# A change to a kernel

A Trainium2 kernel in raw Bass. Each change is traced through the code before it is run; then its result is given, and at the end why.

## The inputs

The reference program's inputs, by name, type and shape:

~~~text
x: float32 [32, 128, 256]
ctx_1024: float32 [32, 128, 256]
L0_ffn_Wr: float32 [256, 8]
L0_ffn_rb: float32 [8]
L0_ffn_W1: float32 [8, 256, 512]
L0_ffn_W2: float32 [8, 512, 256]
L0_ffn_W3: float32 [8, 256, 512]
L0_ffn_Ws1: float32 [256, 512]
L0_ffn_Ws2: float32 [512, 256]
L0_ffn_Ws3: float32 [256, 512]
L1_xattn_w_cq: float32 [256]
L1_xattn_b_cq: float32 []
L1_xattn_w_c: float32 [256]
L1_xattn_b_c: float32 []
L1_xattn_w_q: float32 [256]
L1_xattn_b_q: float32 []
L1_xattn_W_l: float32 [256, 1024]
L1_xattn_b_l: float32 [256]
L1_ffn_W_exp: float32 [256, 1024]
L1_ffn_b_exp: float32 [1024]
L1_ffn_up_weights: float32 [10, 512, 2, 2]
L1_ffn_up_bias: float32 [1024]
L1_ffn_down_weights: float32 [10, 512, 2, 2]
L1_ffn_W_con: float32 [1024, 256]
L1_ffn_b_con: float32 [256]
L1_ffn_down_bias: float32 [256]
~~~

## The kernel

This version passes the check below. Parts that the changes do not touch are left out, as marked.

~~~python
import concourse.bass as bass
from concourse import mybir
from contextlib import ExitStack
F32 = mybir.dt.float32
F16 = mybir.dt.float16
BF16 = mybir.dt.bfloat16
I32 = mybir.dt.int32
ALU = mybir.AluOpType
ACT = mybir.ActivationFunctionType
AX = mybir.AxisListType
MASK_AT, GATE_AT, SLOTS_AT, ROUTED_AT = 16, 22, 42, 48
P = 128
D = 256
C = D // P
EPS = 1e-5
HI, LO = 0, 1
PARTS = ((HI, HI), (HI, LO), (LO, HI))
PS = 4096.0
XS = 64.0
# ... lines 20 to 38 left out
def build_program(nc, x, ctx_in, Wr, rb, W1, W2, W3, Ws1, Ws2, Ws3, w_cq, b_cq, w_c, b_c, w_q, b_q,
                  WlT, b_l, WexpT, b_exp, up_w, up_bias, dn_w, W_con, b_con, dn_bias, out):
    NB = x.shape[0]
    E = W1.shape[0]
# ... lines 43 to 49 left out
    TOPK = 2
    NT = NB * TOPK + E
    NE = (NB * TOPK * P + E * (P - 1)) // P
# ... lines 53 to 55 left out
    sem = lambda name: ctx.enter_context(nc.semaphore(name))
    sems = lambda name, n: [sem(f"{name}{i}") for i in range(n)]
    per = lambda name, shape, dt=F32: ctx.enter_context(nc.sbuf_tensor(name, shape, dt))
# ... lines 59 to 67 left out
    with ctx:
        ident = per("ident", [P, P])
        mhalf = per("mhalf", [P, 1])
        epsc = per("epsc", [P, 1])
        spare = per("spare", [1, 3, 32])
        ones = per("ones", [P, P])
        logits = per("logits", [P, NB, E])
        gate = per("gate", [P, TOPK, NB])
        slot = per("slot", [P, TOPK, NB], I32)
        tile_expert = per("tile_expert", [1, NT], I32)
        wm = per("wm", [P, 3, E, 2, C * H], F16)
        first = per("first", [P, 2, D])
        shared = ctx.enter_context(ExitStack())
        per = lambda name, shape, dt=F32, scope=shared: scope.enter_context(nc.sbuf_tensor(name, shape, dt))
        stage = per("stage", [P, 4, C * H])
# ... lines 83 to 88 stand in the diff
            if eng is nc.vector:
                eng.memset(spare[:, 0, turn[0]:turn[0] + 1], 0.0)
            elif eng is nc.scalar:
                eng.copy(spare[:, 2, turn[0]:turn[0] + 1], ones[0:1, 0:1])
            else:
                eng.tensor_tensor(out=spare[:, 1, turn[0]:turn[0] + 1], in0=ones[0:1, 0:1], in1=ones[0:1, 0:1], op=ALU.mult)
# ... lines 95 to 99 left out
        s_first = sem("s_first")
        with ExitStack() as ph:
            sb = lambda name, shape, dt=F32: ph.enter_context(nc.sbuf_tensor(name, shape, dt))
            ps_ = lambda name, shape, dt=F32: ph.enter_context(nc.psum_tensor(name, shape, dt))
# ... lines 104 to 108 left out
            qs = sb("qs", [P, 2, NH, 4, DH], F16)
            ks = sb("ks", [P, 2, NH, 4, DH], F16)
            qT = sb("qT1", [P, 2, HH, P], F16)
            kT = sb("kT1", [P, 2, HH, P], F16)
            nmx = sb("nmx", [P, 2, 2, P // 2], BF16)
            mT = sb("mT", [P, 2, P], BF16)
            pT = sb("pT", [P, 2, 2, HP2, P])
# ... lines 116 to 124 stand in the diff
            st2 = sb("st2", [P, 4, 6])
            mv2 = sb("mv2", [P, 4, 2])
# ... lines 127 to 133 stand in the diff
            selb = sb("selb", [P, HP2, P], BF16)
            S = ps_("S", [P, 2, HP2, P])
# ... lines 136 to 141 left out
            s_wr, s_k0, s_kf = sem("s_wr"), sem("s_k0"), sem("s_kf")
            s_lx = sems("s_lx", NX)
            s_mv1, s_rs1, s_xn, s_qh, s_ql = (sem(n) for n in ("s_mv1", "s_rs1", "s_xn", "s_qh", "s_ql"))
            s_kv = sem("s_kv")
            s_tq, s_tk, s_eq, s_ek = (sem(n) for n in ("s_tq", "s_tk", "s_eq", "s_ek"))
# ... lines 147 to 152 left out
            s_x1st, s_h1st, s_h1Tst = sems("s_x1st", 2), sems("s_h1st", 2), sems("s_h1Tst", 2)
            CONSTS = 11
            heads = lambda a: a.rearrange("p (h d) -> p h d", h=NH)
            with nc.Block() as block:
                @block.sync
                def _(sp):
# ... lines 159 to 178 left out
                    for t in range(NB + 1):
                        load(t + 6)
                        if t == 6:
                            for j in range(2):
                                sp.wait_ge(s_x1st[j], 16)
                                sp.wait_ge(s_h1Tst[j], 16)
# ... lines 185 to 187 left out
                        if t < NB:
                            fill(t)
                            sp.wait_ge(s_x1, t + 1)
                            sp.dma_start(x1_d[t, :, :], x1[:, t % 2, :]).then_inc(s_x1st[t % 2], 16)
                        if t >= 1:
                            sp.wait_ge(s_h1, t)
                            sp.dma_start(h1_d[t - 1, :, :], h1[:, (t - 1) % 2, :]).then_inc(s_h1st[(t - 1) % 2], 16)
                            sp.wait_ge(s_h1l, t)
                            sp.dma_start(h1T_d[t - 1, :, :], hr[:, (t - 1) % 2, :, :, :]).then_inc(s_h1Tst[(t - 1) % 2], 16)
# ... lines 197 to 206 stand in the diff
                    G.memset(mhalf[:, :], -0.5).then_inc(s_c, 1)
                    G.memset(epsc[:, :], EPS).then_inc(s_c, 1)
                    G.memset(ones[:, :], 1.0).then_inc(s_c, 1)
                    G.memset(ident[:, :], 1.0).then_inc(s_k0, 1)
                    pool.wait_ge(s_k0, 1)
                    G.affine_select(out=ident[:, :], in_=ident[:, :], compare_op=ALU.is_equal, fill=0.0,
                                    base=0, pattern=[[-1, P]], channel_multiplier=1).then_inc(s_k0, 1)
                    def selectors():
                        for g in range(2):
                            rows = slice(g * P // 2, (g + 1) * P // 2)
                            pool.wait_ge(s_kf, 1)
                            pool.wait_ge(s_rs1, 4)
                            pool.wait_ge(s_k0, 2 + g)
                            G.affine_select(out=self_[rows, :, :], in_=self_[rows, :, :], compare_op=ALU.is_equal,
                                            fill=0.0, base=0, pattern=[[-1, HP2], [0, P]],
                                            channel_multiplier=1).then_inc(s_k0, 1)
                    pool.wait_ge(s_c, CONSTS)
                    def rstd(t, s_mv, s_rs, mv, rs):
                        if 0 <= t < NB:
                            k = t % 4
                            pool.wait_ge(s_mv, 2 * t + 2)
                            G.tensor_tensor(out=rs[:, k, 0:1], in0=mv[:, k, 1:2], in1=epsc[:, :], op=ALU.add).then_inc(s_rs, 1)
                            pool.wait_ge(s_rs, 2 * t + 1)
                            G.tensor_tensor(out=rs[:, k, 1:2], in0=rs[:, k, 0:1], in1=mhalf[:, :],
                                            op=ALU.pow).then_inc(s_rs, 1)
                    one = ones[:, 0:1].unsqueeze(1).broadcast_to([P, NH, DH])
                    one2 = ones[:, 0:1].unsqueeze(1).unsqueeze(1).broadcast_to([P, NH, 2, DH])
# ... lines 234 to 246 stand in the diff
                                            op=ALU.mult).then_inc(s_kv, 1)
                            pool.wait_ge(s_kv, 3 * t + 1)
                            G.tensor_tensor(out=ks[:, t % 2, :, 1, :], in0=heads(cb[:, t % NC, :]),
                                            in1=ks[:, t % 2, :, 0, :], op=ALU.subtract).then_inc(s_kv, 1)
                    def query_rest(t):
                        if 0 <= t < NB:
                            pool.wait_ge(s_qh, t + 1)
                            G.tensor_tensor(out=qs[:, t % 2, :, 2, :], in0=heads(xn[:, t % 2, :]),
                                            in1=qs[:, t % 2, :, 0, :], op=ALU.subtract).then_inc(s_ql, 1)
                    for t in range(-4, NB + 1):
                        rstd(t - 1, s_mv2, s_rs2, mv2, rs2)
# ... lines 258 to 264 stand in the diff
                            selectors()
                            pool.wait_ge(s_k0, 4)
# ... lines 267 to 273 stand in the diff
                    V.memset(va[:, :, :, DH + 1:2 * DH], 0.0).then_inc(s_c, 1)
                    V.memset(nmx[:, :, :, :], 0.0).then_inc(s_c, 1)
                    V.memset(zeros[:, :, :], 0.0).then_inc(s_c, 1)
                    dve.wait_ge(s_k0, 2)
                    V.tensor_copy(identh[:, :], ident[:, :]).then_inc(s_c, 1)
                    V.tensor_copy(identb[:, :], ident[:, :]).then_inc(s_c, 1)
                    def stats(t, src, st, mv, s_mv):
                        k = t % 4
                        V.bn_stats(st[:, k, :], src).then_inc(s_mv, 1)
                        dve.wait_ge(s_mv, 2 * t + 1)
                        V.bn_aggr(mv[:, k, :], st[:, k, :]).then_inc(s_mv, 1)
                    def input_stats(t):
                        if 0 <= t < NB:
                            dve.wait_ge(s_lx[t % NX], 32 * (t // NX + 1))
                            if t >= 4:
                                dve.wait_ge(s_xn, t - 3)
                            stats(t, xb[:, t % NX, :], st1, mv1, s_mv1)
# ... lines 291 to 313 left out
                    def attended(t):
                        if 0 <= t < NB:
# ... lines 316 to 323 left out
                            V.tensor_tensor(x1[:, t % 2, :], x1[:, t % 2, :], xb[:, t % NX, :], ALU.add).then_inc(s_x1, 1)
                            dve.wait_ge(s_x1, t + 1)
                            stats(t, x1[:, t % 2, :], st2, mv2, s_mv2)
                    def router(t):
                        if 0 <= t < NB:
                            dve.wait_ge(s_lg, t + 1)
                            V.tensor_scalar(logits[:, t, :], Ml, 1.0 / (16.0 * XS * WS), None, ALU.mult).then_inc(s_lc1, 1)
                    def second_rest(t):
                        if 0 <= t < NB:
                            dve.wait_ge(s_h1e, t + 1)
                            V.scalar_tensor_tensor(hr[:, t % 2, LO, :, :], Mv, XS, hr[:, t % 2, HI, :, :], ALU.mult,
                                                   ALU.subtract).then_inc(s_h1l, 1)
                    def router_weights():
                        dve.wait_ge(s_wr, 17)
                        V.scalar_tensor_tensor(wrp[:, LO, :, :], wr[:, :, :], WS, wrp[:, HI, :, :], ALU.mult,
                                               ALU.subtract).then_inc(s_wr, 1)
# ... lines 340 to 347 stand in the diff
                            selector()
# ... lines 349 to 354 left out
                        input_stats(t + 5)
# ... lines 356 to 362 left out
                def _(act):
                    A = nc.scalar
# ... lines 365 to 382 left out
                    def shift(t, h):
                        if 0 <= t < NB:
# ... lines 385 to 387 left out
                            A.copy(mT[:, h, :], TM).then_inc(s_em[h], 1)
                    def turned_values(t):
                        if 0 <= t < NB:
                            act.wait_ge(s_pv, 2 * t + 2)
                            A.copy(oT[:, :, :], O[:, :, :]).then_inc(s_oe, 1)
                    def second_rows(t):
                        if 0 <= t < NB:
                            act.wait_ge(s_h1t, t + 1)
                            if t >= 2:
                                act.wait_ge(s_h1Tst[t % 2], 16 * (t // 2))
                                act.wait_ge(s_lg, t - 1)
                            A.mul(hr[:, t % 2, HI, :, :], Mv, XS).then_inc(s_h1e, 1)
                    def query_high(t):
                        if 0 <= t < NB:
                            act.wait_ge(s_xn, t + 1)
                            if t >= 2:
# ... lines 404 to 409 stand in the diff
                            act.wait_ge(s_wr, 16)
                            A.mul(wrp[:, HI, :, :], wr[:, :, :], WS).then_inc(s_wr, 1)
# ... lines 412 to 427 left out
                def _(pe):
# ... lines 429 to 450 left out
                    def scores(t, h):
                        if 0 <= t < NB:
# ... lines 453 to 456 left out
                            for j in range(HP2):
                                for g in range(2):
                                    rows = slice(g * P // 2, (g + 1) * P // 2)
# ... lines 460 to 475 left out
                    def scores_turned(t, h):
                        if 0 <= t < NB:
# ... lines 478 to 482 left out
                            for j in range(HP2):
                                for g in range(2):
                                    rows = slice(g * P // 2, (g + 1) * P // 2)
                                    MM(ST[:, g, j, :], kT[rows, t % 2, HP2 * h + j, :], qT[rows, t % 2, HP2 * h + j, :],
                                       start=True, stop=False)
                                for g in range(2):
                                    rows = slice(g * P // 2, (g + 1) * P // 2)
# ... lines 490 to 547 left out
        with ExitStack() as ph:
# ... lines 549 to 585 left out
            s_xh3, s_fh, s_fl, s_wh, s_wl = (sem(n) for n in ("s_xh3", "s_fh", "s_fl", "s_wh", "s_wl"))
            s_ast, s_scat = sems("s_ast", 2), sems("s_scat", 4)
            NP = NB // 2
            onp = stage_on(NP)
# ... lines 590 to 595 left out
            with nc.Block() as block:
                @block.sync
                def _(sp):
# ... lines 599 to 604 left out
                    sp.dma_start(rbb[:, :], rb.rearrange("(o e) -> o e", o=1).broadcast_to([P, E])).then_inc(s_rb, 16)
                    for t in range(-4, NP + 1):
                        for n in split(t + 2):
                            weight(n)
# ... lines 609 to 614 stand in the diff
                        if t == NP - 1:
                            for k in range(4):
                                sp.wait_ge(s_scat[k], 64 * (NP // 4))
                            for i in range(2):
                                sp.dma_start(first[:, i, :], xs_d[i * P:(i + 1) * P, :]).then_inc(s_first, 16)
                        if 0 <= t < NP:
                            sp.wait_ge(s_ad, 2 * t + 2)
                            sp.dma_start(pairs(acc_d, t), ao[:, t % 2, :, :]).then_inc(s_ast[t % 2], 16)
                        if 0 <= t + 3 < NP:
# ... lines 624 to 632 stand in the diff
                        if t < NP:
                            pe.wait_ge(*loaded(t))
                            rows = hq if t == 0 else hp[:, t % 4, :, :, :, :]
# ... lines 636 to 690 left out
                def _(dve):
# ... lines 692 to 696 left out
                    TT, TS, RED = nc.vector.tensor_tensor, nc.vector.tensor_scalar, nc.vector.tensor_reduce
# ... lines 698 to 760 left out
                    def mul(t, h):
                        if t < NP:
                            dve.wait_ge(s_sl, 2 * t + h + 1)
                            if t >= 1:
                                dve.wait_ge(s_fh, 2 * t - 1 + h)
                                dve.wait_ge(s_fl, 2 * t - 1 + h)
                            nc.vector.scalar_tensor_tensor(hf[:, h, :, :], U[h][:, :, :], ES / (XS * WS),
                                                           sg[:, h, :, :], ALU.mult, ALU.mult).then_inc(s_ml, 1)
# ... lines 769 to 773 left out
                    def add(t, j):
                        if t >= 0:
# ... lines 776 to 778 left out
                            rows = xr[:, t % 4, :, :] if t else xq
# ... lines 780 to 830 left out
        per = lambda name, shape, dt=F32: ctx.enter_context(nc.sbuf_tensor(name, shape, dt))
# ... lines 832 to 849 left out
        with ExitStack() as ph:
# ... lines 851 to 875 left out
            s_yst = sems("s_yst", 2)
# ... lines 877 to 883 left out
            with nc.Block() as block:
                @block.sync
                def _(sp):
                    as_col = lambda a: a.rearrange("(c p) -> p c", p=P)
                    as_rows = lambda a, n: a.rearrange("(o d) -> o d", o=1).broadcast_to([P, n])
# ... lines 889 to 894 left out
                    for t in range(-2, NE + 1):
# ... lines 896 to 901 stand in the diff
                        if t + 4 < NE:
                            if t >= 2:
                                sp.wait_ge(s_xt, t + 1)
                            sp.dma_start(xe[:, t % 4, :], xs_d[(t + 4) * P:(t + 5) * P, :]).then_inc(s_xe[t % 4], 16)
# ... lines 906 to 913 stand in the diff
                        if t < NE:
                            if t < 2:
                                pe.wait_ge(s_first, 32)
                            else:
                                pe.wait_ge(s_xe[t % 4], 16 * ((t - 2) // 4 + 1))
                            rows = first[:, t, :] if t < 2 else xe[:, t % 4, :]
# ... lines 920 to 997 left out
                def _(dve):
                    STT = nc.vector.scalar_tensor_tensor
# ... lines 1000 to 1042 left out
                def _(pool):
# ... lines 1044 to 1056 left out
                    TT = nc.gpsimd.tensor_tensor
# ... lines 1058 to 1066 left out
                    def rotate(a, b, w, flip, t):
# ... lines 1068 to 1073 left out
                        TT(out=a, in0=t[0], in1=t[1], op=ALU.add).then_inc(s_bo, 1)
                        count[0] += 1
                        link(TT(out=b, in0=t[2], in1=t[3], op=ALU.add))
                    def between_blocks(mat, width, j, i):
                        st = 2 ** i
                        for q in range(FC // 2):
                            a = q // st * 2 * st + q % st
                            rotate(mat[:, a, :], mat[:, a + st, :],
# ... lines 1082 to 1087 stand in the diff
                        link(TT(out=bdiag[:, j, :].rearrange("p (b n) -> p b n", n=P),
                                in0=ident[:, :].unsqueeze(1).broadcast_to([P, FC, P]),
                                in1=ones[:, :].unsqueeze(1).broadcast_to([P, FC, P]), op=ALU.mult))
# ... lines 1091 to 1126 left out
                    TT(out=blb[:, :], in0=blb[:, :], in1=bl3[:, :], op=ALU.subtract).then_inc(s_b5, 1)
# ... lines 1128 to 1134 left out
                    TT(out=blb[64:P, :], in0=blb[64:P, :], in1=bl3[64:P, :], op=ALU.subtract).then_inc(s_b5, 1)
                    pool.wait_ge(s_b5, 12)
                    TT(out=bl3[64:P, :], in0=blb[64:P, :], in1=one[64:P, :], op=ALU.mult).then_inc(s_b5, 1)
# ... lines 1138 to 1144 stand in the diff
            yg = sb("yg", [P, 2, 2, TOPK, D])
            x2 = sb("x2", [P, 4, 2, D])
# ... lines 1147 to 1170 left out
            Tc, Tq = ps_("Tc", [P, C, 2, P]), ps_("Tq", [P, C, 2, P])
# ... lines 1172 to 1174 left out
            s_yg, s_x3st = sems("s_yg", 2), sems("s_x3st", 2)
            s_y1, s_x2, s_st5, s_mv5, s_ve5, s_rs5, s_c5, s_tp5 = (
                sem(f"s5_{n}") for n in ("y1", "x2", "st", "mv", "ve", "rs", "c5", "tp"))
            s_cw, s_qT, s_cT, s_S, s_nm, s_m5, s_pa, s_pr, s_pn, s_A, s_aT, s_U, s_uT, s_vT = (
# ... lines 1179 to 1189 left out
            with nc.Block() as block:
                @block.sync
                def _(sp):
                    for i in range(-4, NP + 2):
# ... lines 1194 to 1200 left out
                            sp.dma_start(cx[:, p % 3, :, :], pair(ctx_in, p)).then_inc(s_cx[p % 3], 16)
                        p = i - 2
# ... lines 1203 to 1215 stand in the diff
                            if p >= 2:
                                pool.wait_ge(s_x2, p - 1)
# ... lines 1218 to 1224 left out
                        if 0 <= p < NP:
                            pool.wait_ge(s_mv5, 2 * p + 2)
                            nc.gpsimd.tensor_tensor(out=rs5[:, p % 2, :, 0:1], in0=mv5[:, p % 2, :, 1:2],
                                                    in1=epsc[:, :].unsqueeze(1).broadcast_to([P, 2, 1]),
                                                    op=ALU.add).then_inc(s_ve5, 1)
                            pool.wait_ge(s_ve5, p + 1)
                            if p >= 2:
                                pool.wait_ge(s_c5, 2 * p - 2)
# ... lines 1233 to 1246 stand in the diff
                    RED, REC = nc.vector.tensor_reduce, nc.vector.reciprocal
# ... lines 1248 to 1253 left out
                    link(TS(wexp[:, 0, :], wmax[:, 2:4].bitcast(I32), EXP, None, ALU.logical_shift_right))
# ... lines 1255 to 1348 left out
                    for i in range(-2, NP + 2):
# ... lines 1350 to 1358 left out
                        if i == -1:
                            for k in range(2):
# ... lines 1361 to 1372 stand in the diff
                    for i in range(FC):
                        c, n = i * 2 // FC, i * 2 % FC * P
                        act.wait_ge(s_wt6, i + 1)
                        nc.scalar.mul(wup[:, c, HI, n:n + 2 * P], Z5[i % 2][:, 0, :],
# ... lines 1377 to 1419 left out
                    def gathered(p):
                        if 0 <= p < NP:
# ... lines 1422 to 1425 left out
                            for j in range(2):
                                nc.scalar.activation(be[:, p % 2, j, :], M5[:, j, :], ACT.Exp, bias=gm5[:, p % 2, j:j + 1],
                                                     accum_out=bs5[:, p % 2, j:j + 1]).then_inc(s_be, 1)
                    for i in range(-2, NP + 1):
                        weights(i)
                        attention(i)
                        scaled(i + 1)
# ... lines 1433 to 1442 stand in the diff
                        c, b = i * 2 // FC, i * 2 % FC
                        if i >= 2:
                            pe.wait_ge(s_we6, i - 1)
                        for j in range(2):
                            last = nc.tensor.transpose(Z5[i % 2][:, 0, j * P:(j + 1) * P],
                                                       wut[:, b + j, c * P:(c + 1) * P], ident[:, :])
# ... lines 1449 to 1530 left out
                    for i in range(-1, NP + 1):
# ... lines 1532 to 1534 left out
                        project_v(i - 1)
# ... lines 1536 to 1548 stand in the diff
            bo6 = sb("bo6", [P, 3, D])
            T6 = [ph.enter_context(nc.psum_tensor(f"T6{i}", [P, C, P], F32)) for i in range(2)]
            H6 = [ph.enter_context(nc.psum_tensor(f"H6{i}", [P, 2 * P], F32)) for i in range(4)]
            Y6 = [ph.enter_context(nc.psum_tensor(f"Y6{i}", [P, D], F32)) for i in range(2)]
            s_b6, BASE_B = s_kf, 2
# ... lines 1554 to 1559 stand in the diff
            s_x6h, BASE_X = s_xh3, 0
            s_gh, s_gl, BASE_G = s_fh, s_fl, 2 * NP
            RANGE6 = (-4, NP + 1, 4, NP - 4, 4)
            with nc.Block() as block:
                @block.sync
                def _(sp):
# ... lines 1566 to 1571 stand in the diff
                                         ).then_inc(s_l6[k], 16)
                        if isinstance(t, int) and t == -2:
                            sp.dma_start(bo6[:, 0, :], as_rows(b_con)).then_inc(s_w6, 16)
                            sp.dma_start(bo6[:, 1, :], as_rows(dn_bias)).then_inc(s_w6, 16)
                        if onp(t):
                            sp.wait_ge(s_o6, 2 * t + 2 + BASE_1)
# ... lines 1578 to 1600 left out
                def _(dve):
                    def stats(t, a):
                        if onp(t):
# ... lines 1604 to 1606 left out
                            for j in range(2):
                                dve.wait_ge(s_mv6, 4 * t + 1 + j + BASE_2)
                                take_wait(nc.vector)
                                nc.vector.bn_aggr(mv6[:, a, j, :], st6[:, a, j, :]).then_inc(s_mv6, 1)
                    def finish(t, a, j):
                        if onp(t):
                            dve.wait_ge(s_y6, 2 * t + 1 + j + BASE_2)
# ... lines 1614 to 1616 left out
                            nc.vector.scalar_tensor_tensor(o6[:, a % 2, j, :], Y6[j][:, :], wdesc[:, 1:2],
                                                           x6[:, a, j, :], ALU.mult, ALU.add).then_inc(s_a6, 1)
                            dve.wait_ge(s_a6, 2 * t + 1 + j + BASE_1)
                            nc.vector.tensor_tensor(o6[:, a % 2, j, :], o6[:, a % 2, j, :], bo6[:, 2, :],
                                                    ALU.add).then_inc(s_o6, 1)
                    def body(t, k):
# ... lines 1623 to 1644 stand in the diff
                                nc.vector.scalar_tensor_tensor(
                                    g6[:, k % 2, LO, 2 * q:2 * q + 2, :], gf[:, q, :, :], GS,
                                    g6[:, k % 2, HI, 2 * q:2 * q + 2, :], ALU.mult, ALU.subtract).then_inc(s_gl, 1)
                            if q == 1:
                                finish(t - 1, (k - 1) % 4, 0)
                                if not (whole(t) and t < 0):
                                    stats(t + 2, (k + 2) % 4)
                        finish(t - 1, (k - 1) % 4, 1)
                        if whole(t) and t == -1:
                            stats(1, 1)
# ... lines 1655 to 1669 stand in the diff
                                    act.wait_ge(s_h6, FC * t + b + 1 + BASE_2)
                                    act.wait_ge(s_gl, FC // 2 * (t - 1) + q + 1 + BASE_G)
                                    nc.scalar.activation(gf[:, q, j, :], H6[b % 4][:, :], ACT.Gelu, bias=bup[:, b:b + 1],
                                                         scale=wdesc[:, 0:1]).then_inc(s_g6, 1)
                                act.wait_ge(s_g6, FC * t + 2 * q + 2 + BASE_2)
                                if due(2 * t - 2):
                                    act.wait_ge(s_y6, 2 * t - 2 + BASE_2)
                                nc.scalar.mul(g6[:, k % 2, HI, 2 * q:2 * q + 2, :], gf[:, q, :, :], GS).then_inc(s_gh, 1)
                    steps(act, *RANGE6, body)
# ... lines 1679 to 1685 stand in the diff
                            for j in range(2):
                                for c in range(C):
                                    last = nc.tensor.transpose(T6[j][:, c, :], n6[:, k % 2, j, c * P:(c + 1) * P], ident[:, :])
                                last.then_inc(s_t6, 1)
                    def up(t, k, b):
                        if onp(t):
                            pe.wait_ge(s_e6, 2 * t + 2 + BASE_2)
                            if due(FC * t + b - 3):
                                pe.wait_ge(s_g6, FC * t + b - 3 + BASE_2)
# ... lines 1695 to 1701 stand in the diff
                        if onp(t):
                            pe.wait_ge(s_gl, FC // 2 * (t + 1) + BASE_G)
                            if due(2 * t - 1 + j):
                                pe.wait_ge(s_a6, 2 * t - 1 + j + BASE_1)
                            for i, (xp, wp) in enumerate(PARTS):
                                for b in range(FC // 2):
                                    last = nc.tensor.matmul(
                                        Y6[j][:, :], g6[:, k % 2, xp, half * FC // 2 + b, j * P:(j + 1) * P],
# ... lines 1710 to 1752 left out
~~~

## The check

Each version is built for the chip and then run in the instruction-level simulator with its race detector on. The run must end, and the outputs must be finite and agree with the reference within bounds. A version can fail by a data race, a semaphore race, a deadlock, NaN or inf, wrong values, a read of memory that it has not written, or a refusal by the build. The simulator fills memory that was never written with NaN and refuses most reads of bytes that still belong to an earlier tile. The race detector takes semaphore waits and drains, with what follows from them, as order. Queue order serves between TensorE's matmuls and transposes, except in the row-tile case below; on another engine it does not order a compute instruction's write after an earlier compute instruction's read, whatever the distance. It also counts as data races, when nothing orders them, two engines on one PSUM bank and 32-partition quadrant, reads included; two matmuls from different row tiles of one tiling mode into one bank and quadrant; and two Pool instructions in which different Q7 cores both read or both write the same 16 partitions, the cores being counted from each operand's start partition. A wait on an engine's compute instruction covers its earlier compute instructions. Most reads of SBUF or PSUM bytes last written under another tensor's name are refused, padding included.

## Change 1, to the kernel above

~~~diff
--- before.py
+++ after.py
@@ -83,6 +83,10 @@
         wsm = per("wsm", [P, 3, 2, C * H], F16)
         hq = per("hq", [P, 2, 2, C, P], F16)
         xq = per("xq", [P, 2, D])
+        x1 = per("x1", [P, 2, D])
+        h1 = per("h1", [P, 2, D])
+        hr = per("hr", [P, 2, 2, C, P], F16)
+        zeros = per("zeros", [P, 2, D])
         turn = [0]
         def take_wait(eng):
             turn[0] = (turn[0] + 1) % 32
@@ -116,9 +120,6 @@
             va = sb("va", [P, DEEP, NH, 2 * DH])
             oT = sb("oT", [P, HP2, P])
             rec = sb("rec", [P, 2, NH, 1])
-            x1 = sb("x1", [P, 2, D])
-            h1 = sb("h1", [P, 2, D])
-            hr = sb("hr", [P, 2, 2, C, P], F16)
             st1 = sb("st1", [P, 4, 6])
             mv1 = sb("mv1", [P, 4, 2])
             rs1 = sb("rs1", [P, 4, 2])
@@ -127,7 +128,6 @@
             rs2 = sb("rs2", [P, 4, 2])
             wr = sb("wr", [P, C, E])
             wrp = sb("wrp", [P, 2, C, E], F16)
-            zeros = sb("zeros", [P, 2, D])
             identh = sb("identh", [P, P], F16)
             identb = sb("identb", [P, P], BF16)
             self_ = sb("self", [P, HP2, P])
@@ -197,10 +197,6 @@
                     for i in range(NB, NT // 2):
                         sp.dma_start(xs_d[2 * P * i:2 * P * (i + 1), :].rearrange("(a p) d -> p a d", p=P),
                                      zeros[:, :, :]).then_inc(s_zero, 16)
-                    for j in range(2):
-                        sp.wait_ge(s_x1st[j], 16 * (NB // 2))
-                        sp.wait_ge(s_h1st[j], 16 * (NB // 2))
-                        sp.wait_ge(s_h1Tst[j], 16 * (NB // 2))
                 @block.gpsimd
                 def _(pool):
                     G = nc.gpsimd
@@ -234,13 +230,14 @@
                     def keys(t):
                         if 0 <= t < NB:
                             pool.wait_ge(s_lx[t % NX], 32 * (t // NX + 1))
-                            if t >= 1:
-                                pool.wait_ge(s_xn, t + 1)
+                            pool.wait_ge(s_xn, t + 1)
                             if t >= 2:
                                 pool.wait_ge(s_tk, 2 * t - 2)
                             G.tensor_tensor(out=ks[:, t % 2, :, 0:3:2, :],
                                             in0=heads(cb[:, t % NC, :]).unsqueeze(2).broadcast_to([P, NH, 2, DH]),
                                             in1=one2, op=ALU.mult).then_inc(s_kv, 1)
+                            if t == 0:
+                                query_rest(0)
                             if t >= DEEP:
                                 pool.wait_ge(s_pv, 2 * (t - DEEP) + 2)
                             G.tensor_tensor(out=va[:, t % DEEP, :, 0:DH], in0=heads(cb[:, t % NC, :]), in1=one,
@@ -258,7 +255,8 @@
                         if t == -4:
                             rstd(0, s_mv1, s_rs1, mv1, rs1)
                         keys(t + 3)
-                        query_rest(t + 3)
+                        if t + 3 > 0:
+                            query_rest(t + 3)
                         if t >= -3:
                             rstd(t + 4, s_mv1, s_rs1, mv1, rs1)
                         if t == -3:
@@ -267,7 +265,6 @@
                 @block.vector
                 def _(dve):
                     V = nc.vector
-                    V.memset(self_[:, :, :], 1.0).then_inc(s_kf, 1)
                     V.memset(qs[:, :, :, 3, :], 0.0).then_inc(s_c, 1)
                     V.memset(ks[:, :, :, 3, :], 0.0).then_inc(s_c, 1)
                     V.memset(va[:, :, :, DH:DH + 1], 1.0).then_inc(s_c, 1)
@@ -340,8 +337,9 @@
                     def selector():
                         dve.wait_ge(s_k0, 4)
                         V.tensor_copy(selb[:, :, :], self_[:, :, :]).then_inc(s_kf, 1)
+                    input_stats(0)
+                    V.memset(self_[:, :, :], 1.0).then_inc(s_kf, 1)
                     dve.wait_ge(s_c, CONSTS)
-                    input_stats(0)
                     for t in range(-4, NB + 2):
                         router(t - 2)
                         if t == -1:
@@ -404,6 +402,8 @@
                                 act.wait_ge(s_tq, 2 * t - 2)
                             A.copy(qs[:, t % 2, :, 0:2, :],
                                    heads(xn[:, t % 2, :]).unsqueeze(2).broadcast_to([P, NH, 2, DH])).then_inc(s_qh, 1)
+                    act.wait_ge(s_k0, 2)
+                    A.activation(spare[:, 2, 0:1], ident[0:1, 0:1], ACT.Exp)
                     act.wait_ge(s_c, CONSTS)
                     for t in range(-4, NB + 1):
                         if t == -2:
@@ -609,6 +609,10 @@
                         if 1 <= t + 4 < NP:
                             if t >= 0:
                                 sp.wait_ge(s_ad, 2 * t + 2)
+                            if t + 4 == NP - 1:
+                                for j in range(2):
+                                    sp.wait_ge(s_h1Tst[j], 16 * (NB // 2))
+                                    sp.wait_ge(s_x1st[j], 16 * (NB // 2))
                             sp.dma_start(hp[:, t % 4, :, :, :, :].rearrange("p t l c n -> p t (l c n)"),
                                          pairs(h1T_d, t + 4)).then_inc(s_hl[t % 4], 16)
                             sp.dma_start(xr[:, t % 4, :, :], pairs(x1_d, t + 4)).then_inc(s_hl[t % 4], 16)
@@ -624,9 +628,10 @@
                             a = (t + 3) % 4
                             if t >= 1:
                                 sp.wait_ge(s_scat[a], 64 * ((t + 3) // 4))
+                            if t + 3 == NP - 1:
+                                for j in range(2):
+                                    sp.wait_ge(s_h1st[j], 16 * (NB // 2))
                             sp.dma_start(ht[:, a, :, :], pairs(h1_d, t + 3)).then_inc(s_ht[a], 16)
-                    for j in range(2):
-                        sp.wait_ge(s_ast[j], 16 * (NP // 2))
                 @block.tensor
                 def _(pe):
                     def up(t, h):
@@ -896,6 +901,8 @@
                         if t == 8:
                             small_weights()
                         if t == NE - 6:
+                            for j in range(2):
+                                sp.wait_ge(s_ast[j], 16 * (NP // 2))
                             for p in range(3):
                                 sp.dma_start(ax[:, p, :, :], pair(acc_d, p)).then_inc(s_ax[p], 16)
                                 sp.dma_start(cx[:, p, :, :], pair(ctx_in, p)).then_inc(s_cx[p], 16)
@@ -906,8 +913,6 @@
                         if t >= 1:
                             sp.wait_ge(s_yc, t)
                             sp.dma_start(ys_d[(t - 1) * P:t * P, :], ye[:, (t - 1) % 2, :]).then_inc(s_yst[(t - 1) % 2], 16)
-                    for j in range(2):
-                        sp.wait_ge(s_yst[j], 16 * ((NE + 1 - j) // 2))
                 @block.tensor
                 def _(pe):
                     def input_rows(t):
@@ -1082,6 +1087,8 @@
                                    lambda f: big[:, j, i, q, f:f + 1].broadcast_to([P, width]), j == 1,
                                    [bt4[:, x, 0:width] for x in range(4)])
                     load(0)
+                    for j in range(2):
+                        pool.wait_ge(s_ast[j], 16 * (NP // 2))
                     load(1)
                     pool.wait_ge(s_bl, 16 * 11)
                     for j in range(2):
@@ -1138,7 +1145,10 @@
         st6 = per("st6", [P, 4, 2, 6])
         mv6 = per("mv6", [P, 4, 2, 2])
         rs6 = per("rs6", [P, 4, 2, 2])
+        T6s0 = per("T6s0", [P, 2, C, 2, P], F16)
         s_mv6, s_rs6, BASE_2 = s_mv1, s_rs1, 2 * NB
+        s_n6, s_t6, s_e6, BASE_1 = s_xn, s_tq, s_eq, NB
+        s_x6h = s_xh3
         with ExitStack() as ph:
             sb = lambda name, shape, dt=F32: ph.enter_context(nc.sbuf_tensor(name, shape, dt))
             ps_ = lambda name, shape: ph.enter_context(nc.psum_tensor(name, shape, F32))
@@ -1203,13 +1213,13 @@
                         if 0 <= p < NP:
                             sp.wait_ge(s_x3, p + 1)
                             sp.dma_start(pair(x3_d, p), x3[:, p % 2, :, :]).then_inc(s_x3st[p % 2], 16)
-                        if i == NP - 2:
+                        if i == 4:
                             sp.wait_ge(s_x3st[0], 16)
                             sp.dma_start(first[:, :, :], pair(x3_d, 0)).then_inc(s_first, 16)
-                    for j in range(2):
-                        sp.wait_ge(s_x3st[j], 16 * (NP // 2))
                 @block.gpsimd
                 def _(pool):
+                    for j in range(2):
+                        pool.wait_ge(s_yst[j], 16 * ((NE + 1 - j) // 2))
                     for i in range(-3, NP + 1):
                         p = i + 3
                         if 0 <= p < NP:
@@ -1233,14 +1243,15 @@
                             nc.gpsimd.tensor_tensor(out=rs5[:, p % 2, :, 1:2], in0=rs5[:, p % 2, :, 0:1],
                                                     in1=mhalf[:, :].unsqueeze(1).broadcast_to([P, 2, 1]),
                                                     op=ALU.pow).then_inc(s_rs5, 1)
-                    pool.wait_ge(s_mv6, 4 + BASE_2)
-                    nc.gpsimd.tensor_tensor(out=rs6[:, 0, :, 0:1], in0=mv6[:, 0, :, 1:2],
-                                            in1=epsc[:, :].unsqueeze(1).broadcast_to([P, 2, 1]),
-                                            op=ALU.add).then_inc(s_rs6, 1)
-                    pool.wait_ge(s_rs6, 1 + BASE_2)
-                    nc.gpsimd.tensor_tensor(out=rs6[:, 0, :, 1:2], in0=rs6[:, 0, :, 0:1],
-                                            in1=mhalf[:, :].unsqueeze(1).broadcast_to([P, 2, 1]),
-                                            op=ALU.pow).then_inc(s_rs6, 1)
+                        if i == 8:
+                            pool.wait_ge(s_mv6, 4 + BASE_2)
+                            nc.gpsimd.tensor_tensor(out=rs6[:, 0, :, 0:1], in0=mv6[:, 0, :, 1:2],
+                                                    in1=epsc[:, :].unsqueeze(1).broadcast_to([P, 2, 1]),
+                                                    op=ALU.add).then_inc(s_rs6, 1)
+                            pool.wait_ge(s_rs6, 1 + BASE_2)
+                            nc.gpsimd.tensor_tensor(out=rs6[:, 0, :, 1:2], in0=rs6[:, 0, :, 0:1],
+                                                    in1=mhalf[:, :].unsqueeze(1).broadcast_to([P, 2, 1]),
+                                                    op=ALU.pow).then_inc(s_rs6, 1)
                 @block.vector
                 def _(dve):
                     TT, TS, STT = nc.vector.tensor_tensor, nc.vector.tensor_scalar, nc.vector.scalar_tensor_tensor
@@ -1361,12 +1372,23 @@
                                 dve.wait_ge(s_whi, BASE_H + FC + k + 1)
                                 STT(wdp[:, k, LO, :], half(wdn, k), wscale[:, 0, 1:2].bitcast(F32), wdp[:, k, HI, :],
                                     ALU.mult, ALU.subtract).then_inc(s_we6, 1)
-                    dve.wait_ge(s_first, 48)
-                    for j in range(2):
-                        nc.vector.bn_stats(st6[:, 0, j, :], first[:, j, :]).then_inc(s_mv6, 1)
-                    for j in range(2):
-                        dve.wait_ge(s_mv6, 1 + j + BASE_2)
-                        nc.vector.bn_aggr(mv6[:, 0, j, :], st6[:, 0, j, :]).then_inc(s_mv6, 1)
+                        if i == 6:
+                            dve.wait_ge(s_first, 48)
+                            for j in range(2):
+                                nc.vector.bn_stats(st6[:, 0, j, :], first[:, j, :]).then_inc(s_mv6, 1)
+                            for j in range(2):
+                                dve.wait_ge(s_mv6, 1 + j + BASE_2)
+                                nc.vector.bn_aggr(mv6[:, 0, j, :], st6[:, 0, j, :]).then_inc(s_mv6, 1)
+                        if i == 10:
+                            dve.wait_ge(s_rs6, 2 + BASE_2)
+                            for j in range(2):
+                                TS(first[:, j, :], first[:, j, :], mv6[:, 0, j, 0:1], rs6[:, 0, j, 1:2],
+                                   ALU.subtract, ALU.mult).then_inc(s_n6, 1)
+                        if i == NP:
+                            dve.wait_ge(s_x6h, 2)
+                            for j in range(2):
+                                STT(T6s0[:, LO, :, j, :], Tc[:, :, j, :], XS, T6s0[:, HI, :, j, :], ALU.mult,
+                                    ALU.subtract).then_inc(s_e6, 1)
                 @block.scalar
                 def _(act):
                     act.wait_ge(s_wch, BASE_C + SCALED_AT)
@@ -1433,10 +1455,15 @@
                         attended(i)
                         gathered(i)
                         plain(i + 1)
+                        if i == NP - 1:
+                            act.wait_ge(s_t6, 2 + BASE_2)
+                            for j in range(2):
+                                nc.scalar.mul(T6s0[:, HI, :, j, :], Tc[:, :, j, :], XS).then_inc(s_x6h, 1)
                         if i == -2:
                             for k in range(2):
                                 nc.scalar.mul(wdp[:, k, HI, :], half(wdn, k),
                                               wscale[:, 0, 1:2].bitcast(F32)).then_inc(s_whi, 1)
+                    nc.scalar.activation(spare[:, 2, 0:1], ones[0:1, 0:1], ACT.Gelu)
                 @block.tensor
                 def _(pe):
                     for i in range(FC):
@@ -1536,13 +1563,20 @@
                         transpose_weights(i)
                         row_maxima(i)
                         transpose_rows(i + 1)
+                        if i == NP - 1:
+                            pe.wait_ge(s_n6, 2 + BASE_1)
+                            pe.wait_ge(s_cT, NP)
+                            for j in range(2):
+                                for c in range(C):
+                                    last = nc.tensor.transpose(Tc[:, c, j, :], first[:, j, c * P:(c + 1) * P], ident[:, :])
+                                last.then_inc(s_t6, 1)
                         values(i)
                         project_c(i - 1)
         with ExitStack() as ph:
             sb = lambda name, shape, dt=F32: ph.enter_context(nc.sbuf_tensor(name, shape, dt))
             x6 = sb("x6", [P, 4, 2, D])
             n6 = sb("n6", [P, 2, 2, D])
-            T6s = sb("T6s", [P, 2, 2, C, 2, P], F16)
+            T6s = [T6s0, sb("T6s1", [P, 2, C, 2, P], F16)]
             gf = sb("gf", [P, 4, 2, 2 * P])
             g6 = sb("g6", [P, 2, 2, FC, 2 * P], F16)
             o6 = sb("o6", [P, 2, 2, D])
@@ -1554,6 +1588,7 @@
             s_w6, BASE_W = s_ws, 48
             s_l6, BASE_L = s_lx, 32 * (NB // NX)
             whole = lambda t: isinstance(t, int)
+            turns = lambda t: onp(t) and not (whole(t) and t == 0)
             s_n6, s_t6, s_e6, s_a6, s_o6, BASE_1 = s_xn, s_tq, s_eq, s_rc, s_x1, NB
             s_h6, s_g6, s_y6 = s_sc, s_exp, s_pv
             s_ost, BASE_S = s_x1st, 16 * (NB // 2)
@@ -1566,6 +1601,9 @@
                     as_rows = lambda a: a.rearrange("(o d) -> o d", o=1).broadcast_to([P, D])
                     def body(t, k):
                         if onp(t + 4):
+                            if whole(t) and t == 0:
+                                for j in range(2):
+                                    sp.wait_ge(s_x3st[j], 16 * (NP // 2))
                             if due(2 * t + 2):
                                 sp.wait_ge(s_o6, 2 * t + 2 + BASE_1)
                             sp.dma_start(x6[:, k, :, :], x3_d[bass.ds((t + 4) * 2, 2), :, :].rearrange("t p n -> p t n")
@@ -1623,22 +1661,21 @@
                         if isinstance(t, int) and t == 1:
                             dve.wait_ge(s_b6, 1 + BASE_B)
                         q = lambda n: (k + n) % 4
-                        if onp(t + 1):
+                        if turns(t + 1):
                             a = q(1)
                             dve.wait_ge(s_rs6, 2 * t + 4 + BASE_2)
                             if due(2 * t):
                                 dve.wait_ge(s_t6, 2 * t + BASE_2)
-                            rows = first if whole(t) and t == -1 else x6[:, a, :, :]
-                            for j in range(2):
-                                nc.vector.tensor_scalar(n6[:, a % 2, j, :], rows[:, j, :], mv6[:, a, j, 0:1],
+                            for j in range(2):
+                                nc.vector.tensor_scalar(n6[:, a % 2, j, :], x6[:, a, j, :], mv6[:, a, j, 0:1],
                                                         rs6[:, a, j, 1:2], ALU.subtract, ALU.mult).then_inc(s_n6, 1)
                         for q in range(FC // 2):
-                            if q == 2 and onp(t + 1):
+                            if q == 2 and turns(t + 1):
                                 for j in range(2):
                                     a = (k + 1) % 2
                                     dve.wait_ge(s_x6h, 2 * t + 3 + j + BASE_X)
-                                    nc.vector.scalar_tensor_tensor(T6s[:, a, LO, :, j, :], T6[j][:, :, :], XS,
-                                                                   T6s[:, a, HI, :, j, :], ALU.mult,
+                                    nc.vector.scalar_tensor_tensor(T6s[a][:, LO, :, j, :], T6[j][:, :, :], XS,
+                                                                   T6s[a][:, HI, :, j, :], ALU.mult,
                                                                    ALU.subtract).then_inc(s_e6, 1)
                             if onp(t):
                                 dve.wait_ge(s_gh, FC // 2 * t + q + 1 + BASE_G)
@@ -1655,15 +1692,14 @@
                     steps(dve, *RANGE6, body)
                 @block.scalar
                 def _(act):
-                    nc.scalar.activation(spare[:, 2, 0:1], ones[0:1, 0:1], ACT.Gelu)
                     def body(t, k):
                         for q in range(FC // 2):
-                            if q == 2 and onp(t + 1):
+                            if q == 2 and turns(t + 1):
                                 for j in range(2):
                                     act.wait_ge(s_t6, 2 * t + 3 + j + BASE_2)
                                     if due(FC * t):
                                         act.wait_ge(s_h6, FC * t + BASE_2)
-                                    nc.scalar.mul(T6s[:, (k + 1) % 2, HI, :, j, :], T6[j][:, :, :], XS).then_inc(s_x6h, 1)
+                                    nc.scalar.mul(T6s[(k + 1) % 2][:, HI, :, j, :], T6[j][:, :, :], XS).then_inc(s_x6h, 1)
                             if onp(t):
                                 for j in range(2):
                                     b = 2 * q + j
@@ -1679,7 +1715,7 @@
                 @block.tensor
                 def _(pe):
                     def tr(t, k):
-                        if onp(t):
+                        if turns(t):
                             pe.wait_ge(s_n6, 2 * t + 2 + BASE_1)
                             if due(2 * t):
                                 pe.wait_ge(s_e6, 2 * t + BASE_2)
@@ -1695,7 +1731,7 @@
                             for i, (wp, xp) in enumerate(PARTS):
                                 for c in range(C):
                                     last = nc.tensor.matmul(H6[b % 4][:, :], wup[:, c, wp, b * P:(b + 1) * P],
-                                                            T6s[:, k % 2, xp, c, :, :], start=i == 0 and c == 0,
+                                                            T6s[k % 2][:, xp, c, :, :], start=i == 0 and c == 0,
                                                             stop=i == 2 and c == C - 1)
                             last.then_inc(s_h6, 1)
                     def down(t, k, j, half):
~~~

### Trace

1. Hunks, in order:
- x1, h1, hr and zeros move from the first phase's `sb` to `shared`, 2 KiB each per partition.
- The first phase's final waits on `s_x1st`, `s_h1st`, `s_h1Tst` go.
- `keys(0)` waits on `s_xn` and calls `query_rest(0)` in its middle.
- `self_`'s memset moves behind `input_stats(0)`, and both precede the CONSTS wait.
- ACT gains an Exp into `spare`.
- Phase 2 gains store waits before its last pair's loads and loses the `s_ast` waits. These reappear in phase 3, on SP at `t == NE - 6` and on Pool before `load(1)`.
- Phase 3 loses its `s_yst` waits; Pool gains them in phase 4.
- `T6s0` (2 KiB) is new. Pair 0's final LayerNorm and transposes move into phase 4, in `first`, `Tc` and `T6s0`.
- The final `s_x3st` waits move to SP at `t == 0` of phase 6, and `turns` skips pair 0 there.

2. Constants. `s_c` gets three increments from Pool and eight from Vector (qs, ks, va, va, nmx, zeros, identh, identb), which makes 11. `self_` counts on `s_kf`, so CONSTS still holds. `input_stats(0)` waits for `s_lx[0]` at 32 and touches xb, st1 and mv1 only. Pool's `selectors` wait for `s_kf` at 1, and the memset still supplies it before `selector()` makes it 2.

3. Does `query_rest(0)` inside `keys(0)` block Pool? It waits for `s_qh` at 1, from ACT's `query_high(0)`, whose printed wait is `s_xn` at 1. The statistics behind that come from `rstd(0)`, which Pool issued at t = -4, before `keys(0)` at t = -3. The old code waited for the same `s_qh` one call later. `va` and the low keys of block 0 come later. `s_kv` order is unchanged, since `query_rest` increments `s_ql`; `if t + 3 > 0` prevents a second call.

4. The ACT Exp reads `ident` after `s_k0` reaches 2, the affine_select that completes it. `spare[:, 2, 0:1]` is ACT's row of `spare`, and nothing uses its value. Operands are legal.

5. Are early loads of `x1_d` in phase 2 unordered with their stores? The explicit wait covers pair NP-1, blocks NB-2 and NB-1. For earlier blocks the order must come through buffer reuse. For hr it is printed: `act.wait_ge(s_h1Tst[t % 2], 16 * (t // 2))` precedes the write of block t, so SP's `s_h1l` wait for the last block implies the stores through NB-3. The matching waits for x1 and h1 are in left-out lines, but two-slot reuse needs them. The last two blocks stay in flight across the phase edge, and their sources now live in `shared`, so phase 2 buffers cannot take those bytes. All three semaphores are fully waited in phase 2, before the phase that could reuse them.

6. ao after phase 2: the last two stores may be in flight when phase 3 begins. Readers of `acc_d` are covered by SP's wait at `NE - 6`. For ao's own bytes, Pool waits just before `load(1)`. Which phase 3 buffers lie over ao is in left-out lines. The printed lines do not prove an overlap with the second load's buffers.

7. ye after phase 3: Pool waits for both `s_yst` totals before its first instruction, hence before gathers from `ys_d`. Totals are `(NE + 1 - j) // 2` stores of 16 per parity, as before. Yg comes first in phase 4's space and is filled behind that wait. Other early writers' addresses are not printed.

8. Phase 4 chain for pair 0. SP at i = 4 has p = 2, so it stores pair 2 and then waits for `s_x3st[0]` at 16. Could pair 2's increments meet that wait? Pair 2's `s_x3` follows reuse of slot 0, which needs pair 0's store done, so 16 is already there; the old place, `NP - 2`, had more stores behind it. `s_first` rises from 32 to 48. Vector at i = 6 runs two bn_stats and two bn_aggr, giving `s_mv6` = 4 + 2NB. Pool at i = 8 makes `s_rs6` 2 + 2NB. Vector at i = 10 waits for that.

9. The in-place `TS(first...)` writes bytes that Vector's bn_stats read, and queue order does not cover that. The i = 6 waits on `s_mv6` at 1 and 2, and the later `s_rs6` wait behind Pool's wait for 4, cover both reads. The scalars are in SBUF [P, 1] slices of mv6 and rs6, finished by then.

10. Progress: Pool at i = 8 needs Vector's i = 6, and Vector's i = 10 needs Pool's i = 8. The pairs Vector needs by i = 6 are gathered earlier by Pool (p = i + 3), so no circle is visible.

11. Tc at i = NP-1. Its 512 fp32 fill one bank. PE waits for `s_n6` at 2 + NB and `s_cT` at NP, transposes c and j, and increments `s_t6` twice. ACT waits for both, so no PE write overlaps its reads. Vector at i = NP waits for `s_x6h` at 2, after both ACT reads, so ACT and Vector do not meet in the bank. The rate of `s_cT` is in left-out lines. `transpose_rows(NP)` has no pair to process, so the later Tc users visible here are these.

12. Counts in phase 6: `s_n6` enters at NB + 2, `s_t6` and `s_e6` at 2NB + 2, `s_x6h` at 2. At t = 0 pair 1 waits for `s_x6h` at 3 and 4, and `tr(1)` for `s_n6` at 4 + NB. `up(0)` waits for `s_e6` at 2 + 2NB and reads `T6s[0]`, which is T6s0, written under that name in phase 4. Middle t = 5 has k = 1 and T6s[1]; the turned pair goes to T6s[0]. At the end `turns(NP)` equals `onp(NP)`.

13. x3 after phase 4. Loads of pairs 0 to 3 at t = -4 to -1 precede SP's wait, but those pairs were ordered by slot reuse; only the last two are open, and they load after it. For x3's bytes: yg and x2 take 16 KiB, while x6, n6 and T6s1 take 14 KiB, so gf or g6 could lie over x3 if x3 follows directly. ACT's gf write at t = 0 does not visibly follow SP's wait. x3's place is in left-out lines, so this stays a risk, not a finding.

14. Weighing: counts, operand rules and data order close everywhere printed. The riskiest new access is the reuse of ao, ye and x3 bytes while their last stores fly; the `s_ast` and `s_yst` waits close the visible part, and x3 depends on unseen layout. The forecast is a pass, with a data race as the main alternative.

Verdict before the run: it passes the check (chance of passing: 64 in 100).

### Result

The version passed the check. It also gave the right result on a Trainium2 chip.

## Why change 1 passed

A near version failed with a data race:

~~~text
PsumBankConflict: PSUM bank conflict (core 0): DVE READ(Tc) and the earlier Activation READ(Tc) both use PSUM bank 0, partitions 0-31, and nothing orders them: the earlier instruction is Activation instruction #847 and engine DVE is only synchronized with Activation instructions through #846.
Prior Instruction I-23785 : ACT Activation out=[dt.float16@T6s0_set+128:[[1024, 128], [256, 2], [1, 128]]] in=[dt.float32@Tc_set+128:[[512, 128], [256, 2], [1, 128]], 0, 64, 0] func=ActivationFunctionType.Identity  update:S[s_xh3]++1
[cut]
~~~

From that version to this one:

~~~diff
--- before.py
+++ after.py
@@ -1386,6 +1386,6 @@
                                    ALU.subtract, ALU.mult).then_inc(s_n6, 1)
                         if i == NP:
-                            for j in range(2):
-                                dve.wait_ge(s_x6h, 1 + j)
+                            dve.wait_ge(s_x6h, 2)
+                            for j in range(2):
                                 STT(T6s0[:, LO, :, j, :], Tc[:, :, j, :], XS, T6s0[:, HI, :, j, :], ALU.mult,
                                     ALU.subtract).then_inc(s_e6, 1)
~~~

The place where the near version broke is `Tc`, whose 512 fp32 per partition fill one 2 KiB bank. At `i == NP - 1` Scalar reads it twice, `nc.scalar.mul(T6s0[:, HI, :, j, :], Tc[:, :, j, :], XS).then_inc(s_x6h, 1)`. At `i == NP` Vector reads it twice for the LO half. `dve.wait_ge(s_x6h, 2)` stands before both Vector reads, so both Scalar reads have completed by then.

The near version waited `dve.wait_ge(s_x6h, 1 + j)` inside the loop. At j = 0 the value 1 covers only the first Scalar read. The message says this: DVE is synchronized "only" through Activation #846, while #847, with `out` at `T6s0_set+128` and `in` at `Tc_set+128`, is the j = 1 read. The two `j` slices are different columns, so no byte is shared, yet both reads use bank 0, partitions 0-31.

The deciding rule, in the message and in the Trainium skill on PSUM: two engines must not access one bank and 32-partition quadrant at the same time, reads included. The skill records Scalar-read against Vector-read as a measured collision with mostly wrong data. Whether the near version's pair would overlap in time on a chip is not run.

The trace in hindsight. The forecast was right. Step 11 decided it: it recounted 512 fp32 as one bank and closed the pair with `s_x6h` at 2, "after both ACT reads". Steps 5 (x1 and h1 reuse), 6, 7, 8 (slot 0 reuse), 11 (the rate of `s_cT`) and 13 rested in part on left-out lines. The result settles the doubts of steps 6 and 13 over ao and x3 bytes for the checker, which found no race; where those buffers lie stays unseen. Step 14 named that reuse, and not `Tc`, as the riskiest access, but the near version failed on `Tc`.

To carry over. When one engine reads a PSUM tile in several instructions and a second engine then reads it, check that the second engine's first wait covers every earlier read in that bank and quadrant, not only the read of the same columns.
